# A change to a kernel

A Trainium2 kernel in raw Bass. Each change is traced through the code before it is run; then its result is given, and at the end why.

## The inputs

From the reference program:

~~~python
kernel_name = 'mk_dlrm_tower_d1_rec_r8_8f63c8'
~~~

The reference program's inputs, by name, type and shape:

~~~text
r_dense_features: float32 [2048, 128]
ids: int32 [2048, 26]
tbl_0: float32 [1250, 128]
tbl_1: float32 [1000, 128]
tbl_2: float32 [1250, 128]
tbl_3: float32 [12500, 128]
tbl_4: float32 [1250, 128]
tbl_5: float32 [1000, 128]
tbl_6: float32 [125000, 128]
tbl_7: float32 [1000, 128]
tbl_8: float32 [1250, 128]
tbl_9: float32 [1000, 128]
tbl_10: float32 [12500, 128]
tbl_11: float32 [1250, 128]
tbl_12: float32 [1250, 128]
tbl_13: float32 [1250, 128]
tbl_14: float32 [1250, 128]
tbl_15: float32 [1250, 128]
tbl_16: float32 [1250, 128]
tbl_17: float32 [1000, 128]
tbl_18: float32 [1250, 128]
tbl_19: float32 [1250, 128]
tbl_20: float32 [1000, 128]
tbl_21: float32 [1250, 128]
tbl_22: float32 [1000, 128]
tbl_23: float32 [12500, 128]
tbl_24: float32 [1000, 128]
tbl_25: float32 [1000, 128]
W_top1: float32 [607, 512]
b_top1: float32 [512]
W_top2: float32 [512, 256]
b_top2: float32 [256]
W_top3: float32 [256, 1]
~~~

## The kernel

This version passes the check below.

~~~python
from contextlib import ExitStack
import numpy as np
import concourse.bass as bass
from concourse import mybir
F32, F32R, I32 = mybir.dt.float32, mybir.dt.float32r, mybir.dt.int32
ALU = mybir.AluOpType
P = 128
BATCH, D, FEATURES = 2048, 128, 26
TILES = BATCH // P
PER_BLOCK = 2
BLOCKS = TILES // PER_BLOCK
LAST = BLOCKS - 1
COLS = PER_BLOCK * P
VECTORS = FEATURES + 1
HALF = (VECTORS - 1) // 2
PAIRS = VECTORS * HALF
H1, H2 = 512, 256
LAYER1, LAYER2 = H1 // P, H2 // P
LAYERS = LAYER1 + LAYER2 + 1
FIRST_OUTS, LAST_OUTS = range(LAYER1 - 1), range(LAYER1 - 1, LAYER1)
PRODUCT_FEATURES = [1, 5, 7, 9, 17, 20, 22]
ROW_FEATURES = [f for f in range(FEATURES) if f not in PRODUCT_FEATURES]
N_ROW, N_PRODUCT = len(ROW_FEATURES), len(PRODUCT_FEATURES)
SLOT_VECTORS = [0] + [f + 1 for f in ROW_FEATURES] + [f + 1 for f in PRODUCT_FEATURES]
PRODUCT_SLOT = 1 + N_ROW
TABLE_ROWS = 1000
CHUNKS = -(-TABLE_ROWS // P)
ROWS_K = TABLE_ROWS // CHUNKS
ROWS_SPRAY = ROWS_K - ROWS_K % 16
HOT = 4
PARTS = 2
STAGES = 6
GROUPS = [list(range(a, min(a + 4, PRODUCT_SLOT))) for a in range(0, PRODUCT_SLOT, 4)]
N_GROUPS = len(GROUPS)
EVEN_GROUPS, ODD_GROUPS = (N_GROUPS + 1) // 2, N_GROUPS // 2
IN_QUAD = 4
QUADS = P // IN_QUAD
PER_BANK = 4
FILLS = QUADS // PER_BANK
SQUARE = IN_QUAD * VECTORS
WRAPPED = VECTORS + HALF
SPRAY = 32
WRAP_SPRAY = 16
MARGIN = SPRAY - VECTORS
F_PER_K = P // HALF
K_PAIRS = F_PER_K * HALF
K_TILES = 1 + PAIRS // K_PAIRS
SCRATCH_STORES = 2 * IN_QUAD
HIDDEN_LOADS = K_TILES - 1
WEIGHT_LOADS = 7
def pair_rows():
    at = {}
    for a in range(VECTORS):
        for b in range(a + 1, VECTORS):
            at[a, b] = D + len(at)
    rows = []
    for f in range(VECTORS):
        for k in range(1, HALF + 1):
            pair = SLOT_VECTORS[f], SLOT_VECTORS[(f + k) % VECTORS]
            rows.append(at[min(pair), max(pair)])
    return rows
def build(nc, dense, ids, ids_by_feature, tables, W1, b1, W2, b2, W3, y):
    with ExitStack() as ctx:
        def sb(name, shape, dt=F32):
            return ctx.enter_context(nc.sbuf_tensor(name, shape, dt))
        def sem(name):
            return ctx.enter_context(nc.semaphore(name))
        def bank(name):
            return ctx.enter_context(nc.psum_tensor(name, [P, 512], F32))
        all_ids = sb("all_ids", [P, TILES, FEATURES], I32)
        tile_ids = sb("tile_ids", [P, PER_BLOCK, FEATURES], I32)
        spread_ids = sb("spread_ids", [P, N_PRODUCT, COLS], I32)
        rows = sb("rows", [P, PER_BLOCK, PRODUCT_SLOT, D])
        parts = sb("parts", [P, N_PRODUCT, PARTS, CHUNKS, D], F32R)
        one_hot = sb("one_hot", [P, HOT, CHUNKS, COLS], F32R)
        chunk_row = sb("chunk_row", [P, CHUNKS])
        identity = sb("identity", [P, P])
        combined = sb("combined", [P, PER_BLOCK, P, VECTORS])
        ahead = sb("ahead", [P, N_PRODUCT, P])
        dots = sb("dots", [P, SQUARE, PER_BLOCK * QUADS])
        staged = dots[:].rearrange("p c s -> p (c s)")[:, 0:STAGES * CHUNKS * D].rearrange(
            "p (i c d) -> p i c d", i=STAGES, c=CHUNKS)
        hidden0 = sb("hidden0", [P, K_TILES, COLS])
        hidden1 = sb("hidden1", [P, LAYER1, COLS])
        hidden2 = sb("hidden2", [P, LAYER2, PER_BLOCK, P])
        w1 = sb("w1", [P, K_TILES, H1])
        w1_again = sb("w1_again", [P, H1])
        w2 = sb("w2", [P, LAYER1, H2])
        w3 = sb("w3", [P, LAYER2])
        bias1 = sb("bias1", [P, LAYER1])
        bias2 = sb("bias2", [P, LAYER2])
        y_sb = sb("y_sb", [P, TILES])
        scratch = nc.dram_tensor("scratch", (MARGIN + SPRAY, WRAPPED, IN_QUAD, PER_BLOCK * QUADS), F32).ap()
        turned = [bank(f"turned{i}") for i in range(2)]
        looked_up = [bank(f"looked_up{i}") for i in range(2)]
        group_bank = [turned[0], turned[1], looked_up[0], looked_up[1], turned[0]]
        dot_bank = [bank(f"dot_bank{i}") for i in range(2)]
        mlp_bank = [bank(f"mlp_bank{i}") for i in range(2)]
        ids_loaded = sem("ids_loaded")
        spread_loaded = sem("spread_loaded")
        weights_loaded = sem("weights_loaded")
        weights_folded = sem("weights_folded")
        table_loaded = [sem(f"table_loaded{n}") for n in range(N_PRODUCT)]
        high_part_made = sem("high_part_made")
        table_split = sem("table_split")
        identity_cleared = sem("identity_cleared")
        constants_ready = sem("constants_ready")
        tile_may_start = sem("tile_may_start")
        ids_copied = sem("ids_copied")
        tile_ids_ready = sem("tile_ids_ready")
        gathered = [[sem(f"gathered{u}_{g}") for g in range(N_GROUPS)] for u in range(PER_BLOCK)]
        dense_loaded = [sem(f"dense_loaded{u}") for u in range(PER_BLOCK)]
        one_hot_ready = sem("one_hot_ready")
        product_done = sem("product_done")
        product_copied = sem("product_copied")
        ahead_moved = sem("ahead_moved")
        turned_done = sem("turned_done")
        even_copied = sem("even_copied")
        odd_copied = sem("odd_copied")
        dense_kept = sem("dense_kept")
        dots_done = sem("dots_done")
        dots_copied = sem("dots_copied")
        dots_may_change = sem("dots_may_change")
        scratch_stored = sem("scratch_stored")
        hidden_loaded = sem("hidden_loaded")
        layer_done = sem("layer_done")
        layer_copied = sem("layer_copied")
        y_stored = sem("y_stored")
        block = ctx.enter_context(nc.Block())
        TURNS = PER_BLOCK * N_GROUPS
        DOT_FILLS = PER_BLOCK * FILLS
        ids_by_tile = ids.rearrange("(p t) f -> p t f", t=TILES)
        dense_by_tile = dense.rearrange("(p t) d -> p t d", t=TILES)
        def columns(ap, only):
            if only is None:
                return ap
            return ap.rearrange("k (j u i) -> k u j i", j=IN_QUAD, u=PER_BLOCK)[:, only]
        def tile_columns(ap, only):
            return ap[:, 0:COLS] if only is None else ap[:, 0:P]
        @block.sync
        def _(sp):
            def load_dense(m, u):
                sp.dma_start(rows[:, u, 0:1, :],
                             dense_by_tile[:, bass.ds(m * PER_BLOCK + u, 1), :]).then_inc(dense_loaded[u], 16)
            def load_spread_ids(m):
                sp.dma_start(spread_ids[:], ids_by_feature[bass.ds(m, 1), :, :].rearrange(
                    "m f s -> m (f s)").to_broadcast([P, N_PRODUCT * COLS]).rearrange(
                    "p (f s) -> p f s", f=N_PRODUCT)).then_inc(spread_loaded, 16)
            def load_table(n):
                t = tables[PRODUCT_FEATURES[n]]
                if n >= STAGES:
                    sp.wait_ge(table_split, n - STAGES + 1)
                t = t.rearrange("(p c) d -> p c d", c=CHUNKS)
                for a, b in ((0, ROWS_SPRAY), (ROWS_SPRAY, ROWS_K)):
                    sp.dma_start(staged[a:b, n % STAGES, :, :], t[a:b]).then_inc(table_loaded[n], 16)
            def next_spread_ids(m):
                sp.wait_ge(one_hot_ready, (m + 2) * N_PRODUCT)
                load_spread_ids(m + 2)
            def next_dense(m, u):
                sp.wait_ge(turned_done, m * TURNS + (u + 1) * N_GROUPS)
                load_dense(m + 1, u)
            def through_scratch(n, fills, first, only):
                s = slice(0, PER_BLOCK * QUADS) if only is None else slice(only * QUADS, (only + 1) * QUADS)
                sp.wait_ge(dots_copied, fills)
                if not first:
                    sp.wait_ge(hidden_loaded, n * HIDDEN_LOADS * 16)
                for j in range(IN_QUAD):
                    before = MARGIN if j == IN_QUAD - 1 else 0
                    a, r, c = VECTORS * j - before, MARGIN - before, VECTORS * j
                    sp.dma_start(scratch[r:r + SPRAY, 1:VECTORS, j, s],
                                 dots[a:a + SPRAY, c + 1:c + VECTORS, s]).then_inc(scratch_stored, 16)
                    a, r = VECTORS * (j + 1) - WRAP_SPRAY, MARGIN + VECTORS - WRAP_SPRAY
                    sp.dma_start(scratch[r:r + WRAP_SPRAY, VECTORS:WRAPPED, j, s],
                                 dots[a:a + WRAP_SPRAY, c:c + HALF, s]).then_inc(scratch_stored, 16)
                sp.wait_ge(scratch_stored, (n + 1) * SCRATCH_STORES * 16)
                if only is not None:
                    sp.wait_ge(layer_done, (n - 1) * LAYERS + LAYER1)
                for k in range(HIDDEN_LOADS):
                    step = WRAPPED + 1
                    at = MARGIN * WRAPPED + step * F_PER_K * k + 1
                    own = scratch.rearrange("f g j s -> (f g) j s")[at:at + step * F_PER_K, :, s]
                    if only is None:
                        own = own.rearrange("(f k) j s -> f k (j s)", k=step)[:, 0:HALF]
                        sp.dma_start(hidden0[0:K_PAIRS, 1 + k, :], own).then_inc(hidden_loaded, 16)
                    else:
                        to = hidden0[0:K_PAIRS, 1 + k, :].rearrange("p (j u i) -> p j u i", j=IN_QUAD, u=PER_BLOCK)
                        own = own.rearrange("(f k) j s -> f k j s", k=step)[:, 0:HALF]
                        sp.dma_start(to[:, :, only, :], own).then_inc(hidden_loaded, 16)
            sp.dma_start(all_ids[:], ids_by_tile).then_inc(ids_loaded, 16)
            load_spread_ids(0)
            load_table(0)
            load_table(1)
            load_dense(0, 0)
            for n in range(2, N_PRODUCT):
                load_table(n)
            sp.wait_ge(one_hot_ready, N_PRODUCT)
            load_spread_ids(1)
            load_dense(0, 1)
            sp.dma_start(w1[:, 0, :], W1[0:D, :]).then_inc(weights_loaded, 16)
            sp.dma_start(w1_again[:, :], W1[D + PAIRS:D + PAIRS + D, :]).then_inc(weights_loaded, 16)
            sp.dma_start(w1[0:K_PAIRS, 1:K_TILES, :],
                         W1[D:D + PAIRS, :].rearrange("(k p) n -> p k n", p=K_PAIRS)).then_inc(weights_loaded, 16)
            sp.dma_start(w2[:], W2.rearrange("(k p) n -> p k n", p=P)).then_inc(weights_loaded, 16)
            with nc.allow_non_contiguous_dma(reason="a few hundred words of biases, once"):
                sp.dma_start(w3[:], W3.rearrange("(k p) o -> p (k o)", p=P)).then_inc(weights_loaded, 16)
                sp.dma_start(bias1[:], b1.rearrange("(k p) -> p k", p=P)).then_inc(weights_loaded, 16)
                sp.dma_start(bias2[:], b2.rearrange("(k p) -> p k", p=P)).then_inc(weights_loaded, 16)
            def steady(m, first):
                next_dense(m, 0)
                next_spread_ids(m)
                next_dense(m, 1)
                through_scratch(m, (m + 1) * DOT_FILLS, first, None)
            steady(0, True)
            with sp.Fori(1, BLOCKS - 2) as m:
                steady(m, False)
            next_dense(LAST - 1, 0)
            next_dense(LAST - 1, 1)
            through_scratch(LAST - 1, LAST * DOT_FILLS, False, None)
            through_scratch(LAST, LAST * DOT_FILLS + FILLS, False, 0)
            through_scratch(LAST + 1, BLOCKS * DOT_FILLS, False, 1)
            sp.wait_ge(layer_copied, (BLOCKS + 1) * LAYERS)
            sp.dma_start(y.rearrange("(p t) o -> p (t o)", t=TILES), y_sb[:]).then_inc(y_stored, 16)
            sp.wait_ge(y_stored, 16)
        @block.gpsimd
        def _(pool):
            def gather_tile(m, u, first):
                if not first:
                    pool.wait_ge(turned_done, (m - 1) * TURNS + (u + 1) * N_GROUPS)
                    pool.sem_inc(tile_may_start, 1)
                nc.gpsimd.tensor_copy(tile_ids[:, u, :], all_ids[:, bass.ds(m * PER_BLOCK + u, 1), :].rearrange(
                    "p t f -> p (t f)")).then_inc(ids_copied, 1)
                pool.wait_ge(ids_copied, m * PER_BLOCK + u + 1)
                pool.sem_inc(tile_ids_ready, 1)
                for g, slots in enumerate(GROUPS):
                    for slot in slots:
                        if slot == 0:
                            continue
                        f = ROW_FEATURES[slot - 1]
                        nc.gpsimd.indirect_dma_start(
                            rows[:, u, slot, :], None, tables[f][:, :],
                            bass.IndirectOffsetOnAxis(ap=tile_ids[:, u, f:f + 1], axis=0)).then_inc(gathered[u][g], 16)
            nc.gpsimd.memset(identity[:], 0.0).then_inc(identity_cleared, 1)
            nc.gpsimd.iota(chunk_row[:], pattern=[[1, CHUNKS]], base=0, channel_multiplier=CHUNKS,
                           allow_small_or_imprecise_dtypes=True).then_inc(constants_ready, 1)
            pool.wait_ge(identity_cleared, 1)
            nc.gpsimd.affine_select(out=identity[:], in_=identity[:], compare_op=ALU.not_equal, fill=1.0, base=0,
                                    pattern=[[-1, P]], channel_multiplier=1).then_inc(constants_ready, 1)
            pool.wait_ge(ids_loaded, 16)
            for u in range(PER_BLOCK):
                gather_tile(0, u, True)
            with pool.Fori(1, BLOCKS) as m:
                for u in range(PER_BLOCK):
                    gather_tile(m, u, False)
        @block.tensor
        def _(pe):
            def look_up_products(m, first):
                for n in range(N_PRODUCT):
                    pe.wait_ge(one_hot_ready, m * N_PRODUCT + n + 1)
                    if first:
                        pe.wait_ge(table_split, n + 1)
                    if n >= 2:
                        pe.wait_ge(product_copied, m * N_PRODUCT + n - 1)
                    for part in range(PARTS):
                        for c in range(CHUNKS):
                            last = nc.tensor.matmul(looked_up[n % 2][:, 0:COLS], parts[0:ROWS_K, n, part, c, :],
                                                    one_hot[0:ROWS_K, n % HOT, c, :],
                                                    start=(part == 0 and c == 0),
                                                    stop=(part == PARTS - 1 and c == CHUNKS - 1))
                    last.then_inc(product_done, 1)
            def turn_tile(m, u, products):
                pe.wait_ge(product_copied, products)
                pe.wait_ge(dense_loaded[u], (m + 1) * 16)
                for g, slots in enumerate(GROUPS):
                    pe.wait_ge(gathered[u][g], (m + 1) * 16 * (len(slots) - (g == 0)))
                    if g == 4:
                        pe.wait_ge(even_copied, (m * PER_BLOCK + u) * EVEN_GROUPS + 1)
                    for q, slot in enumerate(slots):
                        last = nc.tensor.transpose(group_bank[g][:, q * P:(q + 1) * P], rows[:, u, slot, :], identity[:])
                    last.then_inc(turned_done, 1)
            def dot_tile(m, u, first):
                pe.wait_ge(even_copied, (m * PER_BLOCK + u + 1) * EVEN_GROUPS)
                pe.wait_ge(odd_copied, (m * PER_BLOCK + u + 1) * ODD_GROUPS)
                if u == 0:
                    pe.wait_ge(product_copied, (m + 1) * N_PRODUCT)
                else:
                    pe.wait_ge(ahead_moved, m + 1)
                for b in range(FILLS):
                    i = u * FILLS + b
                    if not first or i >= 2:
                        pe.wait_ge(dots_copied, m * DOT_FILLS + i - 1)
                    for q in range(PER_BANK):
                        at = (b * PER_BANK + q) * IN_QUAD
                        quad = combined[:, u, at:at + IN_QUAD, :].rearrange("d j s -> d (j s)")
                        last = nc.tensor.matmul(dot_bank[b % 2][0:SQUARE, q * SQUARE:(q + 1) * SQUARE], quad, quad,
                                                start=True, stop=True)
                    last.then_inc(dots_done, 1)
            def layer1(n, first, only=None, outs=range(LAYER1)):
                pe.wait_ge(hidden_loaded, (n + 1) * HIDDEN_LOADS * 16)
                pe.wait_ge(dense_kept, n + 1 if only is None else BLOCKS)
                if first:
                    pe.wait_ge(weights_loaded, WEIGHT_LOADS * 16)
                    pe.wait_ge(weights_folded, 1)
                for o in outs:
                    if not first or o >= 2:
                        pe.wait_ge(layer_copied, n * LAYERS + max(0, o - 1))
                    out = tile_columns(mlp_bank[o % 2], only)
                    if only is not None:
                        out = out.rearrange("h (j i) -> h j i", j=IN_QUAD)
                    for k in range(K_TILES):
                        rows_k = P if k == 0 else K_PAIRS
                        last = nc.tensor.matmul(out, w1[0:rows_k, k, o * P:(o + 1) * P],
                                                columns(hidden0[0:rows_k, k, :], only),
                                                start=(k == 0), stop=(k == K_TILES - 1))
                    last.then_inc(layer_done, 1)
            def layer2(n, only=None):
                pe.wait_ge(layer_copied, n * LAYERS + LAYER1)
                for o in range(LAYER2):
                    for k in range(LAYER1):
                        last = nc.tensor.matmul(tile_columns(mlp_bank[o % 2], only), w2[:, k, o * P:(o + 1) * P],
                                                tile_columns(hidden1[:, k, :], only),
                                                start=(k == 0), stop=(k == LAYER1 - 1))
                    last.then_inc(layer_done, 1)
            def layer3(n, only=None):
                pe.wait_ge(layer_copied, n * LAYERS + LAYER1 + LAYER2)
                for u in (range(PER_BLOCK) if only is None else [only]):
                    for k in range(LAYER2):
                        last = nc.tensor.matmul(mlp_bank[0][:, u:u + 1], hidden2[:, k, u, :], w3[:, k:k + 1],
                                                start=(k == 0), stop=(k == LAYER2 - 1))
                last.then_inc(layer_done, 1)
            look_up_products(0, True)
            turn_tile(0, 0, N_PRODUCT)
            dot_tile(0, 0, True)
            look_up_products(1, False)
            turn_tile(0, 1, 2 * N_PRODUCT)
            dot_tile(0, 1, True)
            def steady(m, first):
                turn_tile(m, 0, (m + 1) * N_PRODUCT)
                if not first:
                    layer3(m - 2)
                dot_tile(m, 0, False)
                look_up_products(m + 1, False)
                layer1(m - 1, first, outs=FIRST_OUTS)
                turn_tile(m, 1, (m + 2) * N_PRODUCT)
                layer1(m - 1, first, outs=LAST_OUTS)
                dot_tile(m, 1, False)
                layer2(m - 1)
            steady(1, True)
            with pe.Fori(2, LAST) as m:
                steady(m, False)
            turn_tile(LAST, 0, BLOCKS * N_PRODUCT)
            layer3(LAST - 2)
            dot_tile(LAST, 0, False)
            layer1(LAST - 1, False, outs=FIRST_OUTS)
            turn_tile(LAST, 1, BLOCKS * N_PRODUCT)
            layer1(LAST - 1, False, outs=LAST_OUTS)
            dot_tile(LAST, 1, False)
            layer2(LAST - 1)
            layer3(LAST - 1)
            for u in range(PER_BLOCK):
                layer1(LAST + u, False, u)
                layer2(LAST + u, u)
                layer3(LAST + u, u)
        def group_views(u, g):
            slots = GROUPS[g]
            n = len(slots)
            return (combined[:, u, :, slots[0]:slots[0] + n],
                    group_bank[g][:, 0:n * P].rearrange("d (s p) -> d p s", s=n))
        @block.scalar
        def _(act):
            def copy_products(m, first):
                for n in range(N_PRODUCT):
                    act.wait_ge(product_done, m * N_PRODUCT + n + 1)
                    nc.scalar.copy(combined[:, 0, :, PRODUCT_SLOT + n], looked_up[n % 2][:, 0:P])
                    nc.scalar.copy(ahead[:, n, :], looked_up[n % 2][:, P:COLS]).then_inc(product_copied, 1)
            def move_ahead(m, products):
                act.wait_ge(product_copied, products)
                act.sem_inc(dots_may_change, 1)
                nc.scalar.copy(combined[:, 1, :, PRODUCT_SLOT:VECTORS],
                               ahead[:].rearrange("d n p -> d p n")).then_inc(ahead_moved, 1)
            def copy_turned(m, u):
                for g in range(1, N_GROUPS, 2):
                    act.wait_ge(turned_done, m * TURNS + u * N_GROUPS + g + 1)
                    to, of = group_views(u, g)
                    nc.scalar.copy(to, of).then_inc(odd_copied, 1)
            def copy_dots(m, u, first):
                if u == 0 and not first:
                    act.wait_ge(scratch_stored, m * SCRATCH_STORES * 16)
                    act.sem_inc(dots_may_change, 1)
                for b in range(FILLS):
                    act.wait_ge(dots_done, m * DOT_FILLS + u * FILLS + b + 1)
                    at = u * QUADS + b * PER_BANK
                    nc.scalar.copy(dots[0:SQUARE, :, at:at + PER_BANK],
                                   dot_bank[b % 2][0:SQUARE, 0:PER_BANK * SQUARE].rearrange(
                                       "p (q c) -> p c q", q=PER_BANK)).then_inc(dots_copied, 1)
            for n in range(N_PRODUCT):
                act.wait_ge(table_loaded[n], 32)
                nc.scalar.copy(parts[0:ROWS_K, n, 0, :, :], staged[0:ROWS_K, n % STAGES, :, :]).then_inc(high_part_made, 1)
            copy_products(0, True)
            move_ahead(0, N_PRODUCT)
            copy_turned(0, 0)
            act.wait_ge(table_split, N_PRODUCT)
            copy_dots(0, 0, True)
            copy_products(1, False)
            copy_turned(0, 1)
            copy_dots(0, 1, True)
            move_ahead(1, 2 * N_PRODUCT)
            def steady(m):
                copy_turned(m, 0)
                copy_dots(m, 0, False)
                copy_products(m + 1, False)
                copy_turned(m, 1)
                copy_dots(m, 1, False)
                move_ahead(m + 1, (m + 2) * N_PRODUCT)
            with act.Fori(1, LAST) as m:
                steady(m)
            for u in range(PER_BLOCK):
                copy_turned(LAST, u)
                copy_dots(LAST, u, False)
        @block.vector
        def _(dve):
            def make_low_part(n):
                dve.wait_ge(table_loaded[n], 32)
                dve.wait_ge(high_part_made, n + 1)
                nc.vector.tensor_tensor(parts[0:ROWS_K, n, 1, :, :], staged[0:ROWS_K, n % STAGES, :, :],
                                        parts[0:ROWS_K, n, 0, :, :], ALU.subtract).then_inc(table_split, 1)
            def make_one_hots(m, n, first):
                if n == 0:
                    dve.wait_ge(spread_loaded, (m + 1) * 16)
                if n >= HOT:
                    dve.wait_ge(product_done, m * N_PRODUCT + n - HOT + 1)
                elif not first:
                    dve.wait_ge(product_done, m * N_PRODUCT)
                for c in range(CHUNKS):
                    last = nc.vector.tensor_scalar(one_hot[:, n % HOT, c, :], spread_ids[:, n, :],
                                                   chunk_row[:, c:c + 1], None, ALU.is_equal)
                last.then_inc(one_hot_ready, 1)
            def copy_turned(m, u, first=False):
                if u == 0 and not first:
                    dve.wait_ge(dense_kept, m)
                for g in range(0, N_GROUPS, 2):
                    dve.wait_ge(turned_done, m * TURNS + u * N_GROUPS + g + 1)
                    to, of = group_views(u, g)
                    nc.vector.tensor_copy(to, of).then_inc(even_copied, 1)
            def keep_dense(m, first):
                dve.wait_ge(even_copied, (m * PER_BLOCK + 1) * EVEN_GROUPS + 1)
                if not first:
                    dve.wait_ge(layer_done, (m - 1) * LAYERS + LAYER1)
                for u in range(PER_BLOCK):
                    last = nc.vector.tensor_copy(columns(hidden0[:, 0, :], u),
                                                 combined[:, u, :, 0].rearrange("d (i j) -> d j i", j=IN_QUAD))
                last.then_inc(dense_kept, 1)
            def relu_layer1(n, only=None, outs=range(LAYER1)):
                for o in outs:
                    dve.wait_ge(layer_done, n * LAYERS + o + 1)
                    nc.vector.tensor_scalar(tile_columns(hidden1[:, o, :], only), tile_columns(mlp_bank[o % 2], only),
                                            bias1[:, o:o + 1], 0.0, ALU.add, ALU.max).then_inc(layer_copied, 1)
            def relu_layer2(n, only=None):
                for o in range(LAYER2):
                    dve.wait_ge(layer_done, n * LAYERS + LAYER1 + o + 1)
                    of = tile_columns(mlp_bank[o % 2], only)
                    to = hidden2[:, o, :, :].rearrange("h u (i j) -> h j u i", j=IN_QUAD)
                    if only is None:
                        of = of.rearrange("h (j u i) -> h j u i", j=IN_QUAD, u=PER_BLOCK)
                    else:
                        of, to = of.rearrange("h (j i) -> h j i", j=IN_QUAD), to[:, :, only, :]
                    nc.vector.tensor_scalar(to, of, bias2[:, o:o + 1], 0.0, ALU.add, ALU.max).then_inc(layer_copied, 1)
            def copy_y(n, only=None):
                dve.wait_ge(layer_done, (n + 1) * LAYERS)
                if only is None:
                    to, of = y_sb[:, bass.ds(n * PER_BLOCK, PER_BLOCK)], mlp_bank[0][:, 0:PER_BLOCK]
                else:
                    t = LAST * PER_BLOCK + only
                    to, of = y_sb[:, t:t + 1], mlp_bank[0][:, only:only + 1]
                nc.vector.tensor_copy(to, of).then_inc(layer_copied, 1)
            dve.wait_ge(constants_ready, 2)
            for n in range(N_PRODUCT):
                make_one_hots(0, n, True)
                make_low_part(n)
            copy_turned(0, 0, True)
            for n in range(N_PRODUCT):
                make_one_hots(1, n, False)
            copy_turned(0, 1)
            keep_dense(0, True)
            dve.wait_ge(weights_loaded, WEIGHT_LOADS * 16)
            nc.vector.tensor_tensor(w1[:, 0, :], w1[:, 0, :], w1_again[:], ALU.add).then_inc(weights_folded, 1)
            def steady(m, first):
                copy_turned(m, 0)
                if not first:
                    copy_y(m - 2)
                for n in range(N_PRODUCT):
                    make_one_hots(m + 1, n, False)
                relu_layer1(m - 1, outs=FIRST_OUTS)
                copy_turned(m, 1)
                relu_layer1(m - 1, outs=LAST_OUTS)
                keep_dense(m, False)
                relu_layer2(m - 1)
            steady(1, True)
            with dve.Fori(2, LAST) as m:
                steady(m, False)
            copy_turned(LAST, 0)
            copy_y(LAST - 2)
            relu_layer1(LAST - 1, outs=FIRST_OUTS)
            copy_turned(LAST, 1)
            relu_layer1(LAST - 1, outs=LAST_OUTS)
            keep_dense(LAST, False)
            relu_layer2(LAST - 1)
            copy_y(LAST - 1)
            for u in range(PER_BLOCK):
                relu_layer1(LAST + u, u)
                relu_layer2(LAST + u, u)
                copy_y(LAST + u, u)
_INS = (['r_dense_features', 'ids'] + [f'tbl_{i}' for i in range(FEATURES)]
        + ['W_top1', 'b_top1', 'W_top2', 'b_top2', 'W_top3'])
def kernel(**inputs):
    import concourse.bacc as bacc
    from concourse.bass_utils import run_bass_kernel_spmd as run
    nc = bacc.Bacc("TRN2", target_bir_lowering=False, num_devices=1)
    order = list(range(D)) + pair_rows() + list(range(D + PAIRS, D + PAIRS + D))
    arrays, args = {}, {}
    for name in _INS:
        a = np.asarray(inputs[name])
        if name == 'W_top1':
            a = a[np.array(order)]
        a = np.ascontiguousarray(a)
        arrays["in_" + name] = a
        args[name] = nc.dram_tensor("in_" + name, a.shape, mybir.dt.from_np(a.dtype), kind="ExternalInput").ap()
    a = np.asarray(inputs['ids'])[:, PRODUCT_FEATURES].reshape(P, BLOCKS, PER_BLOCK, N_PRODUCT)
    a = np.ascontiguousarray(a.transpose(1, 3, 2, 0).reshape(BLOCKS, N_PRODUCT, COLS))
    arrays["in_ids_by_feature"] = a
    by_feature = nc.dram_tensor("in_ids_by_feature", a.shape, mybir.dt.from_np(a.dtype), kind="ExternalInput").ap()
    y = nc.dram_tensor("out_y", (BATCH, 1), F32, kind="ExternalOutput").ap()
    build(nc, args['r_dense_features'], args['ids'], by_feature, [args[f'tbl_{i}'] for i in range(FEATURES)],
          args['W_top1'], args['b_top1'], args['W_top2'], args['b_top2'], args['W_top3'], y)
    return run(nc, [arrays], core_ids=[0]).results[0]["out_y"]
~~~

## The check

Each version is built for the chip and then run in the instruction-level simulator with its race detector on. The run must end, and the outputs must be finite and agree with the reference within bounds. A version can fail by a data race, a semaphore race, a deadlock, NaN or inf, wrong values, a read of memory that it has not written, or a refusal by the build. The simulator fills memory that was never written with NaN and refuses most reads of bytes that still belong to an earlier tile.

## Change 1, to the kernel above

~~~diff
--- before.py
+++ after.py
@@ -17,7 +17,7 @@
 H1, H2 = 512, 256
 LAYER1, LAYER2 = H1 // P, H2 // P
 LAYERS = LAYER1 + LAYER2 + 1
-FIRST_OUTS, LAST_OUTS = range(LAYER1 - 1), range(LAYER1 - 1, LAYER1)
+FIRST_OUTS, LAST_OUTS = range(1), range(1, LAYER1)
 PRODUCT_FEATURES = [1, 5, 7, 9, 17, 20, 22]
 ROW_FEATURES = [f for f in range(FEATURES) if f not in PRODUCT_FEATURES]
 N_ROW, N_PRODUCT = len(ROW_FEATURES), len(PRODUCT_FEATURES)
@@ -37,6 +37,7 @@
 QUADS = P // IN_QUAD
 PER_BANK = 4
 FILLS = QUADS // PER_BANK
+DOT_BANKS = 3
 SQUARE = IN_QUAD * VECTORS
 WRAPPED = VECTORS + HALF
 SPRAY = 32
@@ -94,7 +95,7 @@
         turned = [bank(f"turned{i}") for i in range(2)]
         looked_up = [bank(f"looked_up{i}") for i in range(2)]
         group_bank = [turned[0], turned[1], looked_up[0], looked_up[1], turned[0]]
-        dot_bank = [bank(f"dot_bank{i}") for i in range(2)]
+        dot_bank = [bank("dot_bank0"), bank("dot_bank1"), turned[1]]
         mlp_bank = [bank(f"mlp_bank{i}") for i in range(2)]
         ids_loaded = sem("ids_loaded")
         spread_loaded = sem("spread_loaded")
@@ -173,7 +174,7 @@
                     sp.dma_start(scratch[r:r + WRAP_SPRAY, VECTORS:WRAPPED, j, s],
                                  dots[a:a + WRAP_SPRAY, c:c + HALF, s]).then_inc(scratch_stored, 16)
                 sp.wait_ge(scratch_stored, (n + 1) * SCRATCH_STORES * 16)
-                if only is not None:
+                if not first:
                     sp.wait_ge(layer_done, (n - 1) * LAYERS + LAYER1)
                 for k in range(HIDDEN_LOADS):
                     step = WRAPPED + 1
@@ -267,8 +268,10 @@
                                                     start=(part == 0 and c == 0),
                                                     stop=(part == PARTS - 1 and c == CHUNKS - 1))
                     last.then_inc(product_done, 1)
-            def turn_tile(m, u, products):
+            def turn_tile(m, u, products, first=False):
                 pe.wait_ge(product_copied, products)
+                if not first:
+                    pe.wait_ge(dots_copied, (m * PER_BLOCK + u) * FILLS)
                 pe.wait_ge(dense_loaded[u], (m + 1) * 16)
                 for g, slots in enumerate(GROUPS):
                     pe.wait_ge(gathered[u][g], (m + 1) * 16 * (len(slots) - (g == 0)))
@@ -277,7 +280,7 @@
                     for q, slot in enumerate(slots):
                         last = nc.tensor.transpose(group_bank[g][:, q * P:(q + 1) * P], rows[:, u, slot, :], identity[:])
                     last.then_inc(turned_done, 1)
-            def dot_tile(m, u, first):
+            def dot_tile(m, u):
                 pe.wait_ge(even_copied, (m * PER_BLOCK + u + 1) * EVEN_GROUPS)
                 pe.wait_ge(odd_copied, (m * PER_BLOCK + u + 1) * ODD_GROUPS)
                 if u == 0:
@@ -285,13 +288,12 @@
                 else:
                     pe.wait_ge(ahead_moved, m + 1)
                 for b in range(FILLS):
-                    i = u * FILLS + b
-                    if not first or i >= 2:
-                        pe.wait_ge(dots_copied, m * DOT_FILLS + i - 1)
+                    if b >= DOT_BANKS:
+                        pe.wait_ge(dots_copied, m * DOT_FILLS + u * FILLS + b - DOT_BANKS + 1)
                     for q in range(PER_BANK):
                         at = (b * PER_BANK + q) * IN_QUAD
                         quad = combined[:, u, at:at + IN_QUAD, :].rearrange("d j s -> d (j s)")
-                        last = nc.tensor.matmul(dot_bank[b % 2][0:SQUARE, q * SQUARE:(q + 1) * SQUARE], quad, quad,
+                        last = nc.tensor.matmul(dot_bank[b % DOT_BANKS][0:SQUARE, q * SQUARE:(q + 1) * SQUARE], quad, quad,
                                                 start=True, stop=True)
                     last.then_inc(dots_done, 1)
             def layer1(n, first, only=None, outs=range(LAYER1)):
@@ -328,32 +330,31 @@
                                                 start=(k == 0), stop=(k == LAYER2 - 1))
                 last.then_inc(layer_done, 1)
             look_up_products(0, True)
-            turn_tile(0, 0, N_PRODUCT)
-            dot_tile(0, 0, True)
+            turn_tile(0, 0, N_PRODUCT, True)
+            dot_tile(0, 0)
+            turn_tile(0, 1, N_PRODUCT)
+            dot_tile(0, 1)
             look_up_products(1, False)
-            turn_tile(0, 1, 2 * N_PRODUCT)
-            dot_tile(0, 1, True)
             def steady(m, first):
                 turn_tile(m, 0, (m + 1) * N_PRODUCT)
                 if not first:
                     layer3(m - 2)
-                dot_tile(m, 0, False)
+                dot_tile(m, 0)
                 look_up_products(m + 1, False)
+                turn_tile(m, 1, (m + 2) * N_PRODUCT)
                 layer1(m - 1, first, outs=FIRST_OUTS)
-                turn_tile(m, 1, (m + 2) * N_PRODUCT)
+                dot_tile(m, 1)
                 layer1(m - 1, first, outs=LAST_OUTS)
-                dot_tile(m, 1, False)
                 layer2(m - 1)
             steady(1, True)
             with pe.Fori(2, LAST) as m:
                 steady(m, False)
             turn_tile(LAST, 0, BLOCKS * N_PRODUCT)
             layer3(LAST - 2)
-            dot_tile(LAST, 0, False)
-            layer1(LAST - 1, False, outs=FIRST_OUTS)
+            dot_tile(LAST, 0)
+            layer1(LAST - 1, False)
             turn_tile(LAST, 1, BLOCKS * N_PRODUCT)
-            layer1(LAST - 1, False, outs=LAST_OUTS)
-            dot_tile(LAST, 1, False)
+            dot_tile(LAST, 1)
             layer2(LAST - 1)
             layer3(LAST - 1)
             for u in range(PER_BLOCK):
@@ -390,7 +391,7 @@
                     act.wait_ge(dots_done, m * DOT_FILLS + u * FILLS + b + 1)
                     at = u * QUADS + b * PER_BANK
                     nc.scalar.copy(dots[0:SQUARE, :, at:at + PER_BANK],
-                                   dot_bank[b % 2][0:SQUARE, 0:PER_BANK * SQUARE].rearrange(
+                                   dot_bank[b % DOT_BANKS][0:SQUARE, 0:PER_BANK * SQUARE].rearrange(
                                        "p (q c) -> p c q", q=PER_BANK)).then_inc(dots_copied, 1)
             for n in range(N_PRODUCT):
                 act.wait_ge(table_loaded[n], 32)
@@ -400,9 +401,9 @@
             copy_turned(0, 0)
             act.wait_ge(table_split, N_PRODUCT)
             copy_dots(0, 0, True)
-            copy_products(1, False)
             copy_turned(0, 1)
             copy_dots(0, 1, True)
+            copy_products(1, False)
             move_ahead(1, 2 * N_PRODUCT)
             def steady(m):
                 copy_turned(m, 0)
@@ -449,8 +450,8 @@
                     last = nc.vector.tensor_copy(columns(hidden0[:, 0, :], u),
                                                  combined[:, u, :, 0].rearrange("d (i j) -> d j i", j=IN_QUAD))
                 last.then_inc(dense_kept, 1)
-            def relu_layer1(n, only=None, outs=range(LAYER1)):
-                for o in outs:
+            def relu_layer1(n, only=None):
+                for o in range(LAYER1):
                     dve.wait_ge(layer_done, n * LAYERS + o + 1)
                     nc.vector.tensor_scalar(tile_columns(hidden1[:, o, :], only), tile_columns(mlp_bank[o % 2], only),
                                             bias1[:, o:o + 1], 0.0, ALU.add, ALU.max).then_inc(layer_copied, 1)
@@ -477,10 +478,12 @@
                 make_one_hots(0, n, True)
                 make_low_part(n)
             copy_turned(0, 0, True)
-            for n in range(N_PRODUCT):
+            for n in range(HOT):
                 make_one_hots(1, n, False)
             copy_turned(0, 1)
             keep_dense(0, True)
+            for n in range(HOT, N_PRODUCT):
+                make_one_hots(1, n, False)
             dve.wait_ge(weights_loaded, WEIGHT_LOADS * 16)
             nc.vector.tensor_tensor(w1[:, 0, :], w1[:, 0, :], w1_again[:], ALU.add).then_inc(weights_folded, 1)
             def steady(m, first):
@@ -489,9 +492,8 @@
                     copy_y(m - 2)
                 for n in range(N_PRODUCT):
                     make_one_hots(m + 1, n, False)
-                relu_layer1(m - 1, outs=FIRST_OUTS)
                 copy_turned(m, 1)
-                relu_layer1(m - 1, outs=LAST_OUTS)
+                relu_layer1(m - 1)
                 keep_dense(m, False)
                 relu_layer2(m - 1)
             steady(1, True)
@@ -499,9 +501,8 @@
                 steady(m, False)
             copy_turned(LAST, 0)
             copy_y(LAST - 2)
-            relu_layer1(LAST - 1, outs=FIRST_OUTS)
+            relu_layer1(LAST - 1)
             copy_turned(LAST, 1)
-            relu_layer1(LAST - 1, outs=LAST_OUTS)
             keep_dense(LAST, False)
             relu_layer2(LAST - 1)
             copy_y(LAST - 1)
~~~

### Trace

1. The diff, hunk by hunk.
 - `FIRST_OUTS` becomes 0, `LAST_OUTS` 1..3. `DOT_BANKS = 3`.
 - `dot_bank` becomes dot_bank0, dot_bank1 and `turned[1]`, which is also `group_bank[1]`.
 - SP: the wait on `layer_done` before the hidden0 loads now applies for every `not first`.
 - PE: `turn_tile` gains a wait on `dots_copied`. `dot_tile` loses `first`, rotates over three banks and waits only for b >= 3. The prologue puts tile (0,1) before the block 1 products. Steady puts turn(m,1) before FIRST_OUTS and dot(m,1) before LAST_OUTS. In the last block, layer1(LAST-1) is whole, before turn(LAST,1).
 - ACT: reads `b % DOT_BANKS`; its prologue is reordered.
 - DVE: `relu_layer1` is whole; one_hots(1,·) is split at HOT; steady and tail are reordered.

2. Constants: N_PRODUCT 7, five groups (3 even, 2 odd), FILLS 8, DOT_FILLS 16, LAYERS 7, HIDDEN_LOADS 3, SCRATCH_STORES 8. PSUM still has 2+2+2+2 = 8 banks. A fill uses 4 × 108 = 432 columns, under 512. Every changed call matches its new signature; no call still passes `outs` to `relu_layer1` or a third argument to `dot_tile`.

3. Can a fill overwrite a bank still being read? For b = 3, tile (0,0), the wait is 0+0+3-3+1 = 1, so fill 0 is copied. For b = 7 it is 5, so fill 4 (bank 1) is copied; b = 7 is in bank 1. For b = 0..2 there is no wait in `dot_tile`, but turn_tile(m,u) before it waited for (2m+u)*8, all fills of earlier tiles. For m = 3, u = 1 that is 56, and the preceding tile (3,0) ends at 48+8 = 56. In (0,0) no fill was there before. ACT reads with the same b % 3, so it copies the bank written.

4. Does `turned[1]` collide between its two uses? Group 1 transposes write it; ACT reads it and increments `odd_copied`. dot_tile waits `odd_copied` for (2m+u+1)*2, which covers group 1 of this tile, before fill 2. Fills 2 and 5 of that tile are read by ACT; the next turn_tile waits for all eight. DVE copies only groups 0, 2 and 4, hence turned[0] and looked_up[0]. The Trainium skill's PSUM page says two engines in one bank and quadrant collide even at different columns; these waits cover the whole bank. Each dot matmul has start=True and stop=True, so bits left by transposes are not accumulated upon.

5. Prologue on the looked_up banks. turn(0,1,7) writes groups 2 and 3 to looked_up after `product_copied` 7, so all block 0 products are evacuated. look_up(1) then overwrites them for n = 0 and 1 without a product wait, but dot(0,1) before it waited even_copied 6 and odd_copied 4. Both are closed.

6. Prologue deadlock? PE: turn(0,1) needs dots_copied 8. ACT does move_ahead(0), copy_turned(0,0), table_split 7, copy_dots(0,0), which ask nothing of later PE work. Then copy_turned(0,1) and copy_dots(0,1) match PE's turn and dot, and copy_products(1) matches look_up(1). DVE makes one_hots(1,0..3) with product_done 7, already met, and spread_loaded 32, issued by SP at one_hot_ready 7. It then copies tile (0,1), and keep_dense(0) needs even_copied 4. Slot 4 needs product_done 8, which look_up(1) gives after dot(0,1); its input one_hot 8 exists. Had all seven stayed before copy_turned(0,1), a cycle would exist; the split avoids it. Dense tile 1 is loaded before SP waits for one_hot_ready 14.

7. SBUF hazards of the moved prologue. copy_products(1) writes combined tile 0 after product_done 8; PE had completed dot(0,0) by then, and matmuls complete in program order by the skill's TensorE page. It overwrites `ahead`, read by move_ahead(0); dot(0,1) waited ahead_moved 1 and precedes product_done 8. move_ahead(1) writes combined tile 1 after ACT saw dots_done 16. keep_dense(0) reads columns that copy_turned(1,0) rewrites only after dense_kept 1. One-hot slots 0..3 are rewritten after product_done 7.

8. hidden0: dot(m,1) no longer follows all of layer1(m-1), so dots_copied alone no longer frees hidden0. The new wait is (m-1)*7+4. For m = 1 it is 4, all of layer1(0); for m = 6 it is 39 = 5*7+4, all of layer1(5). That closes the DMA write against PE reads. keep_dense(m) has the same wait for k = 0. For m = 0 nothing read hidden0 earlier.

9. Does that wait make a cycle? Scratch stores are complete before it, so ACT's scratch_stored wait in copy_dots(m+1,0) does not depend on it. layer1(m-1) needs hidden_loaded m*48, from through_scratch(m-1), whose own wait was layer1(m-2), done in PE's previous trip. Dense and ids of the next block are requested before through_scratch(m). No cycle appears.

10. Steady, m = 3. PE: turn(3,0) needs dots_copied 48; layer3(1); dot(3,0); look_up(4); turn(3,1) needs 56, and ACT did copy_dots(3,0) before copy_products(4). Then layer1(2) o=0 needs layer_copied 14, met by copy_y(1). dot(3,1) needs even and odd copies and ahead_moved 4, the latter from ACT's previous trip. Then o=1 needs 14, o=2 needs 15, o=3 needs 16. DVE order is copy_turned(3,0), copy_y(1), one_hots(4), copy_turned(3,1), relu_layer1(2), keep_dense(3). Out 0 is issued after turn(3,1), and no PE instruction before copy_turned(3,1) wants layer_copied 15. mlp banks alternate with the unchanged waits; layer2 needs 18.

11. First trip, m = 1: o = 1 is unwaited, and mlp_bank1 is unused so far. weights_folded comes after one_hots(1), whose products precede layer1(0). Last block: PE does layer1(6) whole, then turn(7,1); DVE does relu_layer1(6), then copy_turned(7,1). dot(7,1) needs that copy only. Its turn waits 120 = 112+8, from ACT's copy_dots(7,0). layer2(6) needs layer_copied 46, given. keep_dense(7) waits layer_done 46, met by layer1(6). The single-tile tail is unchanged.

12. Semaphores: `dots_copied` is raised only by ACT and `layer_done` only by PE, each in order, so the new waits cannot be met by another source. Index mapping is unchanged, so values hold. The riskiest new access is fill 2 into turned[1]; it is closed by odd_copied before it and by `pe.wait_ge(dots_copied, (m * PER_BLOCK + u) * FILLS)` after it. The forecast is a pass.

Verdict before the run: it passes the check (chance of passing: 92 in 100).

### Result

The version passed the check.

## Why change 1 passed

A near version failed with a data race:

~~~text
RaceCondition: Single-core race (core 0)
WRITE(hidden0) without proper synchronization with prior op READ(hidden0) which is PE instruction #558, but this WRITE is only synchronized with PE instructions through #548. The current op is SDMA packets on HWDGE queue of SP (qSPDynamicHW) engines 0,1,2,3,4,5,6,7,8 (#51 on engine 0).
Prior Instruction I-1180 :  PE Matmult out=[dt.float32@mlp_bank1_set:[[512, 128], [1, 256]]] in=[dt.float32@hidden0_set+256:[[1024, 117], [1, 256]], dt.float32@w1_set+896:[[2048, 117], [1, 128]]] start_tensor_calc=False stop_tensor_calc=False tile_size=(128, 128) tile_position=(0, 0) 
[cut]
~~~

From that version to this one:

~~~diff
--- before.py
+++ after.py
@@ -175,5 +175,5 @@
                                  dots[a:a + WRAP_SPRAY, c:c + HALF, s]).then_inc(scratch_stored, 16)
                 sp.wait_ge(scratch_stored, (n + 1) * SCRATCH_STORES * 16)
-                if only is not None:
+                if not first:
                     sp.wait_ge(layer_done, (n - 1) * LAYERS + LAYER1)
                 for k in range(HIDDEN_LOADS):
~~~

The easiest place to break is `hidden0`. The change issues `dot_tile(m, 1)` before `layer1(m - 1, first, outs=LAST_OUTS)`, with outs 1 to 3 left. SP's wait for `dots_copied` in `through_scratch(m, ...)` therefore shows only that PE finished the dots, not the later layer 1 matmuls that read `hidden0`. In the old order the dots came after all of layer 1, and that wait protected the buffer.

The line that keeps it right is `if not first:` over `sp.wait_ge(layer_done, (n - 1) * LAYERS + LAYER1)`. It asks for 4 at n = 1 and 39 at n = 6, which is the last out of layer1(n - 1).

The near version had `if only is not None:`, so the whole-block loads skipped this wait. Its message names a `WRITE(hidden0)` on SP's queue, ordered with PE only through #548, against a read by #558. That read is at `hidden0_set+256` with `w1_set+896` into `mlp_bank1`: k = 1 and o = 3, since 512 + 3 × 128 = 896. It is one of the moved outs.

The rule, from the code and the message, is that a semaphore that shows only earlier PE work done (here ACT's `dots_copied`) does not order a later PE read. The wait closes no cycle, because layer1(n - 1) needs, of the `hidden0` loads on SP, only those up to through_scratch(n - 1).

On a chip. No chip run of this version is shown, and a pass in the simulator leaves that open.

The trace in hindsight. The forecast was right. Step 8 decided it: it saw that `dots_copied` alone no longer frees `hidden0`, and gave the waits 4 and 39, which recount correctly. Step 9 showed that the wait makes no cycle.

Step 11 is false in "dot(7,1) needs that copy only". `dot_tile` also waits for `odd_copied` 32 and `ahead_moved` 8, both raised by ACT. ACT's own order supplies them, so the finding stands.

The result settles the doubts over bank sharing on `turned[1]` and over the prologue order, in the simulator only. The cycle in step 6, with all seven one-hots before the copy, was not run.

To carry over. When consumer work is moved behind the instruction whose semaphore frees its input buffer, check that the writer also waits on a semaphore that shows the last moved read done, and that this wait closes no cycle.
